# Routing counts through a DRAM bounce, wider staging for the expert results, immediate output stores, and retimed router, mask and tail work

A Trainium2 kernel in Tile, reviewed for correctness before it was run.

## The reference

~~~python
import numpy as np
import jax
import jax.numpy as jnp
def _softmax(x, axis=-1):
    return jax.nn.softmax(x, axis=axis)
def _gelu(x):
    return jax.nn.gelu(x, approximate=True)
def _silu(x):
    return jax.nn.silu(x)
def _sigmoid(x):
    return jax.nn.sigmoid(x)
def _layernorm(x, axis=-1, eps=1e-05):
    m = jnp.mean(x, axis=axis, keepdims=True)
    v = jnp.var(x, axis=axis, keepdims=True)
    return (x - m) / jnp.sqrt(v + eps)
def _scatter_add(tgt, idx, src, axis=0):
    return tgt.at[idx].add(src)
def _segment_sum(src, seg, n):
    return jax.ops.segment_sum(src, seg, n)
kernel_name = 'mk_prb_d1_jaxref_r8_c9dc63'
def setup_inputs(seed: int=0):
    np.random.seed(seed)
    _w = jnp.asarray
    def _L0_attn_setup():
        import jax, jax.numpy as jnp
        import numpy as np
        HEADS = 16
        SCALE = 8.0
        EPS = 1e-12
        def _l2norm(t):
            n = jnp.sqrt(jnp.sum(t * t, axis=-1, keepdims=True))
            return t / jnp.maximum(n, EPS)
        key = jax.random.key(seed)
        k0, k1, k2, k3, k4 = jax.random.split(key, 5)
        b, n, d = (1, 512, 128)
        w_scale = 1.0 / np.sqrt(d)
        return {'x': jax.random.normal(k0, (b, n, d), dtype=jnp.float32), 'Wq': jax.random.normal(k1, (d, d), dtype=jnp.float32) * w_scale, 'Wk': jax.random.normal(k2, (d, d), dtype=jnp.float32) * w_scale, 'Wv': jax.random.normal(k3, (d, d), dtype=jnp.float32) * w_scale, 'Wo': jax.random.normal(k4, (d, d), dtype=jnp.float32) * w_scale}
    _L0_attn_in = _L0_attn_setup()
    def _L0_ffn_setup():
        import jax, jax.numpy as jnp
        import numpy as np
        B, S, H, M, E, K = (4, 256, 128, 512, 8, 2)
        key = jax.random.key(seed)
        ks = jax.random.split(key, 6)
        x = jax.random.normal(ks[0], (B, S, H), dtype=jnp.float32)
        Wr = jax.random.normal(ks[1], (E, H), dtype=jnp.float32) * (1.0 / np.sqrt(H))
        W1 = jax.random.normal(ks[2], (E, M, H), dtype=jnp.float32) * np.sqrt(2.0 / (H + M))
        b1 = jax.random.normal(ks[3], (E, M), dtype=jnp.float32) * 1e-06
        W2 = jax.random.normal(ks[4], (E, H, M), dtype=jnp.float32) * np.sqrt(2.0 / (H + M))
        b2 = jax.random.normal(ks[5], (E, H), dtype=jnp.float32) * 1e-06
        return {'x': x, 'Wr': Wr, 'W1': W1, 'b1': b1, 'W2': W2, 'b2': b2}
    _L0_ffn_in = _L0_ffn_setup()
    _d = {'L0_attn_x': _L0_attn_in['x'], 'L0_attn_Wq': _L0_attn_in['Wq'], 'L0_attn_Wk': _L0_attn_in['Wk'], 'L0_attn_Wv': _L0_attn_in['Wv'], 'L0_attn_Wo': _L0_attn_in['Wo'], 'L0_ffn_Wr': _L0_ffn_in['Wr'], 'L0_ffn_W1': _L0_ffn_in['W1'], 'L0_ffn_b1': _L0_ffn_in['b1'], 'L0_ffn_W2': _L0_ffn_in['W2'], 'L0_ffn_b2': _L0_ffn_in['b2']}
    _x0 = _d['L0_attn_x']
    _d['L0_attn_x'] = jax.random.normal(jax.random.fold_in(jax.random.key(seed), 1), (16, 512, 128), dtype=_x0.dtype)
    del _x0
    return _d
def reference(L0_attn_x, L0_attn_Wq, L0_attn_Wk, L0_attn_Wv, L0_attn_Wo, L0_ffn_Wr, L0_ffn_W1, L0_ffn_b1, L0_ffn_W2, L0_ffn_b2):
    def _L0_attn_ref(x, Wq, Wk, Wv, Wo):
        import jax, jax.numpy as jnp
        import numpy as np
        HEADS = 16
        SCALE = 8.0
        EPS = 1e-12
        def _l2norm(t):
            n = jnp.sqrt(jnp.sum(t * t, axis=-1, keepdims=True))
            return t / jnp.maximum(n, EPS)
        b, n, d = x.shape
        h = HEADS
        dh = d // h
        def proj(W):
            y = jnp.einsum('bnd,df->bnf', x, W)
            return y.reshape(b, n, h, dh).transpose(0, 2, 1, 3)
        q, k, v = (proj(Wq), proj(Wk), proj(Wv))
        q = _l2norm(q)
        k = _l2norm(k)
        sim = jnp.einsum('bhid,bhjd->bhij', q, k) * SCALE
        mask_value = -jnp.finfo(sim.dtype).max
        causal = jnp.triu(jnp.ones((n, n), dtype=bool), 1)
        sim = jnp.where(causal, mask_value, sim)
        attn = jax.nn.softmax(sim, axis=-1)
        o = jnp.einsum('bhij,bhjd->bhid', attn, v)
        o = o.transpose(0, 2, 1, 3).reshape(b, n, d)
        return jnp.einsum('bnf,fd->bnd', o, Wo)
    def _L0_ffn_ref(x, Wr, W1, b1, W2, b2):
        import jax, jax.numpy as jnp
        import numpy as np
        B, S, H, M, E, K = (4, 256, 128, 512, 8, 2)
        logits = jnp.einsum('bsh,eh->bse', x, Wr)
        probs = jax.nn.softmax(logits, axis=-1)
        top_v, top_i = jax.lax.top_k(probs, K)
        top_v = top_v / jnp.sum(top_v, axis=-1, keepdims=True)
        out = jnp.zeros_like(x)
        for e in range(E):
            w_e = jnp.sum(jnp.where(top_i == e, top_v, 0.0), axis=-1)
            h = jnp.einsum('bsh,mh->bsm', x, W1[e]) + b1[e]
            h = jax.nn.gelu(h, approximate=False)
            y = jnp.einsum('bsm,hm->bsh', h, W2[e]) + b2[e]
            out = out + y * w_e[..., None]
        return out
    x = L0_attn_x
    xn = _layernorm(x, axis=-1)
    x = x + _L0_attn_ref(xn, L0_attn_Wq, L0_attn_Wk, L0_attn_Wv, L0_attn_Wo) + _L0_ffn_ref(xn, L0_ffn_Wr, L0_ffn_W1, L0_ffn_b1, L0_ffn_W2, L0_ffn_b2)
    return x
_drawn_inputs = setup_inputs
def setup_inputs(seed=0):
    import zlib
    import numpy as np
    out = dict(_drawn_inputs(seed))
    spreads = {}
    factors = {}
    for name, (base, spread) in spreads.items():
        noise = np.random.default_rng([zlib.crc32(name.encode()), seed]).standard_normal(out[name].shape)
        drawn = base * np.exp(spread * noise) if base else spread * noise
        out[name] = jnp.asarray(drawn.astype(out[name].dtype))
    for name, factor in factors.items():
        out[name] = (out[name] * factor).astype(out[name].dtype)
    return out
~~~

## The kernel before

This version passed the check below.

~~~python
from contextlib import ExitStack
from types import SimpleNamespace
import concourse.bass as bass
import concourse.tile as tile
from concourse import mybir
from concourse.bass import ts
from concourse.masks import make_identity
from concourse._compat import with_exitstack
F32 = mybir.dt.float32
I32 = mybir.dt.int32
AF = mybir.ActivationFunctionType
ALU = mybir.AluOpType
AX = mybir.AxisListType
PSUM = bass.MemoryType.PSUM
HEADS = 16
SCALE = 8.0
L2_EPS = 1e-12
LN_EPS = 1e-5
@with_exitstack
def attention_moe_kernel(
    ctx: ExitStack,
    tc: tile.TileContext,
    x: bass.AP,
    wq: bass.AP,
    wk: bass.AP,
    wv: bass.AP,
    wo: bass.AP,
    wrT: bass.AP,
    w1T: bass.AP,
    b1T: bass.AP,
    w2T: bass.AP,
    b2: bass.AP,
    out: bass.AP,
):
    nc = tc.nc
    B, S, D = x.shape
    E = wrT.shape[1]
    M = w1T.shape[2]
    P = 128
    NC = S // P
    NM = M // P
    DH = D // HEADS
    VW = 12
    TB = 32
    NQKV = 3 * D
    NG = 4
    GB = 4
    LAG = 2
    PAIR = 5
    PER = NG // 2 * PAIR
    T = B * S
    NT = B * NC
    BT = 2 * P
    NB = 2 * T // BT + E - 1
    NR = 3
    NFILL = -(-NB * BT // (P * NR))
    SLOTS = NFILL * P * NR
    ROW = D + 4
    FIRST = B - 2
    AHEAD = (FIRST - 1) // 2
    const = ctx.enter_context(tc.tile_pool(name="const", bufs=1))
    keep = ctx.enter_context(tc.tile_pool(name="keep", bufs=1))
    x_sb = []
    def load_x(b):
        t = keep.tile([P, NC, D], F32, tag=f"x{b}", name=f"x{b}")
        nc.sync.dma_start(t, x[b].rearrange("(c p) d -> p c d", p=P))
        x_sb.append(t)
    wall = const.tile([P, NQKV], F32, name="wall")
    wr_sb = const.tile([P, 32], F32, name="wr_sb")
    wo_sb = const.tile([P, D], F32, name="wo_sb")
    b1_sb = const.tile([P, E, NM], F32, name="b1_sb")
    nc.vector.memset(wr_sb, 0.0)
    nc.scalar.dma_start(wr_sb[:, :E], wrT)
    for n, w in enumerate((wq, wk, wv)):
        nc.scalar.dma_start(wall[:, n * D : (n + 1) * D], w)
    nc.scalar.dma_start(wo_sb, wo)
    nc.scalar.dma_start(b1_sb, b1T)
    for b in range(B):
        load_x(b)
    dram = ctx.enter_context(
        tc.tile_pool(name="dram", bufs=1, space=bass.MemoryType.DRAM)
    )
    slots = dram.tile([SLOTS, ROW], F32, name="slots")
    results = dram.tile([2 * T, D], F32, name="results")
    ident = const.tile([P, P], F32, name="ident")
    make_identity(nc, ident)
    hm4 = const.tile([P, NG, P // (NG * DH)], F32, name="hm4")
    nc.gpsimd.memset(hm4, 1.0)
    for sign, base in ((1, 0), (-1, DH - 1)):
        nc.gpsimd.affine_select(
            out=hm4,
            in_=hm4,
            compare_op=ALU.is_ge,
            fill=0.0,
            base=base,
            pattern=[[-sign * DH, NG], [-sign * NG * DH, P // (NG * DH)]],
            channel_multiplier=sign,
        )
    hmask = const.tile([P, NG], F32, name="hmask")
    nc.vector.tensor_reduce(hmask, hm4, AX.X, ALU.add)
    causal = const.tile([P, P], F32, name="causal")
    nc.gpsimd.memset(causal, 1.0)
    nc.gpsimd.affine_select(
        out=causal, in_=causal, compare_op=ALU.is_ge, fill=0.0, base=0,
        pattern=[[1, P]], channel_multiplier=-1,
    )
    tri = const.tile([P, E, E], F32, name="tri")
    nc.gpsimd.memset(tri, 1.0)
    nc.gpsimd.affine_select(
        out=tri,
        in_=tri,
        compare_op=ALU.is_gt,
        fill=0.0,
        base=0,
        pattern=[[1, E], [-1, E]],
        channel_multiplier=0,
    )
    xnT2 = [
        keep.tile([P, 2, S], F32, tag=f"xnT{b}", name=f"xnT{b}") for b in range(0, B, 2)
    ]
    xnT = [xnT2[b // 2][:, b % 2] for b in range(B)]
    pos = keep.tile([P, 2, NT], I32, name="pos")
    bexp = keep.tile([P, NB], F32, name="bexp")
    bexp_i = keep.tile([P, NB], I32, name="bexp_i")
    bias1 = keep.tile([P, NB, NM], F32, name="bias1")
    pool = lambda name, bufs, **kw: ctx.enter_context(
        tc.tile_pool(name=name, bufs=bufs, **kw)
    )
    p1 = pool("p1", 1)
    p2 = pool("p2", 2)
    sm = pool("sm", 2)
    exp_p = pool("exp_p", 4)
    ps_sim = pool("ps_sim", 3, space=PSUM)
    ps_av = pool("ps_av", 1, space=PSUM)
    ps_m = pool("ps_m", 1, space=PSUM)
    av = ps_av.tile([P, S], F32, name="av")
    nc.vector.memset(av, 0.0)
    def misc(name):
        return ps_m.tile([P, 512], F32, tag="misc", name=name)
    def SIM(name):
        return ps_sim.tile([P, 2, S], F32, tag="sim", name=name)[:, 0]
    vaugs = [
        p1.tile([P, NC, HEADS, VW], F32, tag=f"vaug{n}", name=f"vaug{n}") for n in range(2)
    ]
    rctx = ExitStack()
    rs = rctx.enter_context(tc.tile_pool(name="rs", bufs=1))
    rows_all = rs.tile([P, NT, ROW], F32, name="rows")
    rows = [rows_all[:, b * NC : (b + 1) * NC] for b in range(B)]
    lg = rs.tile([P, NT, E], F32, name="lg")
    wsel = rs.tile([P, 2, NT], F32, name="wsel")
    sels = [rs.tile([P, NT, E], F32, tag=f"sel{k}", name=f"sel{k}") for k in range(2)]
    st = rs.tile([P, NT, 6], F32, name="st")
    rstd = rs.tile([P, NT], F32, name="rstd")
    shift = rs.tile([P, NT], F32, name="shift")
    ones = rs.tile([P, P], F32, name="ones")
    upper = rs.tile([P, P], F32, name="upper")
    iota_b = rs.tile([P, NB], F32, name="iota_b")
    steps_bt = rs.tile([P, T // BT], F32, name="steps_bt")
    back_e = rs.tile([P, E], F32, name="back_e")
    def scratch(name, n):
        return rs.tile([P, NB * E], F32, tag="scratch", name=name, bufs=2)[:, :n]
    def stats(b):
        for c in range(NC):
            nc.vector.bn_stats(st[:, b * NC + c], x_sb[b][:, c])
    def newton(y, var, t, steps):
        for _ in range(steps):
            nc.vector.tensor_mul(t, y, y)
            nc.vector.tensor_mul(t, t, var)
            nc.vector.scalar_tensor_tensor(y, t, 1.5, y, ALU.add, ALU.mult)
    def guess(y, var):
        nc.vector.tensor_scalar(
            y.bitcast(I32), var.bitcast(I32), -0.5, float(0x5F3759DF), ALU.mult, ALU.add
        )
    def by_log(y, var):
        nc.scalar.activation(y, var, AF.Ln)
        nc.scalar.activation(y, y, AF.Exp, scale=-0.5)
    def refine(y, var, t, steps):
        nc.vector.tensor_single_scalar(var, var, -0.5, ALU.mult)
        newton(y, var, t, steps)
    def scales(b0, b1, root):
        cols = slice(b0 * NC, b1 * NC)
        n = (b1 - b0) * NC
        have = {}
        even, odd = st[:, cols, 1], st[:, cols, 4]
        def variance():
            dif = have["dif"] = sm.tile([P, n], F32, tag="dif", name=f"dif{b0}")
            var = have["var"] = sm.tile([P, n], F32, tag="var", name=f"var{b0}")
            nc.vector.tensor_sub(dif, even, odd)
            nc.vector.tensor_mul(var, dif, dif)
            nc.vector.scalar_tensor_tensor(
                var, var, D / 4.0, st[:, cols, 2], ALU.mult, ALU.add
            )
            nc.vector.tensor_add(var, var, st[:, cols, 5])
            nc.vector.tensor_scalar(var, var, 1.0 / D, LN_EPS, ALU.mult, ALU.add)
            if root:
                nc.scalar.activation(var, var, AF.Sqrt)
            else:
                by_log(rstd[:, cols], var)
        def shifts():
            dif = have["dif"]
            if root:
                nc.vector.reciprocal(rstd[:, cols], have["var"])
            else:
                refine(rstd[:, cols], have["var"], dif, 1)
            nc.vector.tensor_add(dif, even, odd)
            nc.vector.scalar_tensor_tensor(
                shift[:, cols], dif, -0.5, rstd[:, cols], ALU.mult, ALU.mult
            )
        return variance, shifts
    def normalise(b, engines):
        for c, engine in enumerate(engines):
            i = b * NC + c
            to, what = rows[b][:, c, :D], x_sb[b][:, c]
            by, less = rstd[:, i : i + 1], shift[:, i : i + 1]
            if engine is nc.scalar:
                nc.scalar.activation(to, what, AF.Identity, bias=less, scale=by)
            elif engine is nc.vector:
                nc.vector.tensor_scalar(to, what, by, less, ALU.mult, ALU.add)
            else:
                on_pool(nc.gpsimd.tensor_scalar, to, what, by, less, ALU.mult, ALU.add)
    def turn_x(b, bank, copy):
        for c in range(NC):
            nc.tensor.transpose(bank[:, ts(c, P)], rows[b][:, c, :D], ident)
        copy(xnT[b], bank)
    turned = {}
    def logits(b0):
        lt = misc(f"lt{b0}")
        for g in range(GB):
            nc.tensor.matmul(
                lt[32 * g : 32 * g + 32], wr_sb, xnT[b0 + g], start=True, stop=True
            )
        ltT = turned[b0] = scratch(f"ltT{b0}", S)
        nc.vector.tensor_copy(ltT, lt)
    def turn_logits(b0):
        ltT = turned.pop(b0)
        pt = misc(f"lg{b0}")
        for c in range(NC):
            nc.tensor.transpose(pt[:, ts(c, P)], ltT[:, ts(c, P)], ident)
        nc.vector.tensor_copy(
            lg[:, b0 * NC : (b0 + GB) * NC].rearrange("p (g c) e -> p c g e", g=GB),
            pt.rearrange("p (c g w) -> p c g w", g=GB, w=32)[:, :, :, :E],
        )
    def route():
        three = [P, NT, E]
        wide = lambda t: t.unsqueeze(2).to_broadcast(three)
        tops = [rs.tile([P, NT], F32, name=f"mx{k}") for k in range(2)]
        at = rs.tile([P, NT], F32, name="at")
        have = {}
        def per_expert(name):
            return scratch(name, NT * E).rearrange("p (n e) -> p n e", e=E)
        def best(k):
            seen = have["rest"] if k else lg
            nc.vector.tensor_reduce(tops[k], seen, AX.X, ALU.max)
            val = have["val"] = per_expert(f"val{k}")
            nc.vector.tensor_tensor(val, seen, wide(tops[k]), ALU.is_equal)
        def pick(k):
            val = have["val"]
            nc.vector.tensor_mul(val, val, back_e.unsqueeze(1).to_broadcast(three))
            nc.vector.tensor_reduce(at, val, AX.X, ALU.max)
        def mark(k):
            nc.vector.tensor_tensor(sels[k], have["val"], wide(at), ALU.is_equal)
            if not k:
                nc.vector.tensor_scalar(
                    rows_all[:, :, D + 1], at, -1.0, float(E), ALU.mult, ALU.add
                )
                rest = have["rest"] = per_expert("rest")
                nc.vector.scalar_tensor_tensor(
                    rest, sels[0], -3.0e38, lg, ALU.mult, ALU.add
                )
        def weights():
            pr = have["pr"] = per_expert("pr")
            nc.vector.tensor_sub(pr, lg, wide(tops[0]))
            for k in range(2):
                nc.vector.tensor_sub(wsel[:, k], tops[k], tops[0])
        def exps():
            nc.scalar.activation(have["pr"], have["pr"], AF.Exp)
            nc.scalar.activation(wsel, wsel, AF.Exp)
        def shares():
            sums = have["sums"] = rs.tile([P, NT], F32, name="sums")
            each = sums.unsqueeze(1).to_broadcast([P, 2, NT])
            nc.vector.tensor_reduce(sums, have["pr"], AX.X, ALU.add)
            nc.vector.reciprocal(sums, sums)
            nc.vector.tensor_mul(wsel, wsel, each)
        def gates():
            sums = have["sums"]
            nc.vector.tensor_add(sums, wsel[:, 0], wsel[:, 1])
            nc.vector.reciprocal(sums, sums)
            nc.vector.tensor_mul(rows_all[:, :, D + 2], wsel[:, 0], sums)
            nc.vector.tensor_sub(wsel[:, 1], wsel[:, 1], wsel[:, 0])
            nc.vector.tensor_mul(rows_all[:, :, D + 3], wsel[:, 1], sums)
        picks = [lambda f=f, k=k: f(k) for k in range(2) for f in (best, pick, mark)]
        return picks + [weights, exps, shares, gates]
    def place():
        have = {}
        def per_expert(name, n=NT):
            return scratch(name, n * E).rearrange("p (n e) -> p n e", e=E)
        def new(name, shape):
            return rs.tile(shape, F32, tag=name, name=name)
        def taken():
            both = have["both"] = per_expert("both")
            nc.vector.tensor_add(both, sels[0], sels[1])
        def count():
            counted = misc("counted")
            cnt = have["cnt"] = new("cnt", [NT, E])
            for e in range(E):
                nc.tensor.matmul(
                    counted[:NT, e : e + 1], have["both"][:, :, e], ones[:, 0:1],
                    start=True, stop=True,
                )
            nc.vector.tensor_copy(cnt, counted[:NT, :E])
        def total():
            total = misc("total")
            nc.tensor.matmul(total[:, :E], ones[:NT], have["cnt"], start=True, stop=True)
            tot = have["tot"] = new("tot", [P, E])
            nc.vector.tensor_copy(tot, total[:, :E])
        def starts():
            many = T // BT
            more = scratch("more", E * many).rearrange("p (e n) -> p e n", n=many)
            nblk, start, end = (new(n, [P, E]) for n in ("nblk", "start", "end"))
            nc.vector.tensor_tensor(
                more,
                have["tot"].unsqueeze(2).to_broadcast([P, E, many]),
                steps_bt.unsqueeze(1).to_broadcast([P, E, many]),
                ALU.is_gt,
            )
            nc.vector.tensor_reduce(nblk, more, AX.X, ALU.add)
            sq = new("sq", [P, E, E])
            nc.vector.tensor_mul(sq, tri, nblk.unsqueeze(1).to_broadcast([P, E, E]))
            nc.vector.tensor_reduce(start, sq, AX.X, ALU.add)
            nc.vector.tensor_add(end, start, nblk)
            nc.vector.tensor_single_scalar(start, start, float(BT), ALU.mult)
            have.update(start=start, end=end)
        def earlier():
            have["early"] = per_expert("early")[:NT]
            nc.vector.tensor_mul(
                have["early"],
                have["cnt"].unsqueeze(1).to_broadcast([NT, NT, E]),
                upper[:NT, :NT].unsqueeze(2).to_broadcast([NT, NT, E]),
            )
        def slot():
            ahead = misc("ahead").rearrange("p (n e) -> p n e", e=E)
            nc.tensor.matmul(ahead, upper, have["both"], start=True, stop=False)
            nc.tensor.matmul(ahead, ones[:NT], have["early"], start=False, stop=True)
            have["slot"] = per_expert("slot")
            nc.vector.tensor_add(
                have["slot"], ahead,
                have["start"].unsqueeze(1).to_broadcast([P, NT, E]),
            )
        def choose(k):
            mine = per_expert(f"mine{k}")
            at = new("slot_k", [P, NT])
            nc.vector.tensor_mul(mine, have["slot"], sels[k])
            nc.vector.tensor_reduce(at, mine, AX.X, ALU.add)
            nc.vector.tensor_copy(pos[:, k], at)
            if k:
                sends.extend(
                    lambda k=k, i=i: send(k, i) for i in range(NT) for k in range(2)
                )
        def ended():
            past = have["past"] = per_expert("past", NB)
            nc.vector.tensor_tensor(
                past,
                iota_b.unsqueeze(2).to_broadcast([P, NB, E]),
                have["end"].unsqueeze(1).to_broadcast([P, NB, E]),
                ALU.is_ge,
            )
        def owners():
            nc.vector.tensor_reduce(bexp, have["past"], AX.X, ALU.add)
            nc.vector.tensor_scalar_min(bexp, bexp, float(E - 1))
            nc.vector.tensor_copy(bexp_i, bexp)
        def own():
            have["own"] = per_expert("own", NB)
            nc.vector.tensor_tensor(
                have["own"],
                bexp.unsqueeze(2).to_broadcast([P, NB, E]),
                iota_b[:, :E].unsqueeze(1).to_broadcast([P, NB, E]),
                ALU.is_equal,
            )
        def bias(m):
            have["part"] = per_expert(f"part_m{m}", NB)
            nc.vector.tensor_mul(
                have["part"], have["own"],
                b1_sb[:, :, m].unsqueeze(1).to_broadcast([P, NB, E]),
            )
        def biased(m):
            nc.vector.tensor_reduce(bias1[:, :, m], have["part"], AX.X, ALU.add)
        return [
            taken, count, total, starts, earlier, slot, lambda: choose(0), lambda: choose(1)
        ], [ended, owners, own] + [
            lambda f=f, m=m: f(m) for m in range(NM) for f in (bias, biased)
        ]
    sends = []
    issued = [None, []]
    def on_pool(op, *args, sent=False, **kw):
        with ExitStack() as order:
            if issued[0] is not None:
                order.enter_context(tc.issue_after(issued[0].ins))
            if not sent:
                for dma in issued[1]:
                    order.enter_context(tc.issue_after(dma.ins))
            ins = op(*args, **kw)
        if sent:
            issued[1].append(ins)
        else:
            issued[:] = [ins, []]
        return ins
    def send(k, i):
        dma = on_pool(
            nc.gpsimd.indirect_dma_start,
            slots[:, :],
            bass.IndirectOffsetOnAxis(ap=pos[:, k, i : i + 1], axis=0),
            rows[i // NC][:, i % NC],
            None,
            sent=True,
        )
        apart(dma, "sent")
    def apart(ins, group):
        tc.declare_no_dep(ins.ins, group=group, reason="rows of their own")
        tc.add_to_no_dep_group(group, ins.ins)
    W1, W2, W3 = P, 2 * P, 3 * P
    stages, sums_of = [], []
    for r in range(0, NG, 2):
        stages += [
            ((r, 0, 0),), ((r, 1, 0), (r, 3, W3)), ((r, 2, 0), (r + 1, 2, W2)),
            ((r + 1, 0, 0),), ((r + 1, 1, 0), (r + 1, 3, W3)),
        ]
        n = len(stages) - PAIR
        sums_of += [
            ((n, 0),), ((n + 1, 0), (n + 1, 1)), ((n + 2, 0),),
            ((n + 3, 0), (n + 2, 1)), ((n + 4, 0), (n + 4, 1)),
        ]
    live, plan = {}, {}
    ON_DVE = (1, 4, 6, 9)
    def at_stage(t, step):
        plan.setdefault(t, []).append(step)
    def prep(b):
        t0 = PER * b
        s = live[b] = {}
        s["vaug"] = vaugs[b % 2]
        def proj(c, bank=misc):
            if not c:
                s["qkv"] = p2.tile([P, NC, NQKV], F32, tag="qkv", name=f"qkv{b}")
            pp = bank(f"proj{b}_{c}")
            nc.tensor.matmul(
                pp[:, :NQKV], xnT[b][:, ts(c, P)], wall, start=True, stop=True
            )
            nc.scalar.copy(s["qkv"][:, c], pp[:, :NQKV])
        heads = lambda t: t.rearrange("p c (h d) -> p c h d", d=DH)
        def squares(c):
            if not c:
                s["qkn"] = p1.tile([P, NC, 2 * D], F32, tag="qkn", name=f"qkn{b}")
            qk = s["qkv"][:, c, : 2 * D]
            on_pool(nc.gpsimd.tensor_mul, s["qkn"][:, c], qk, qk)
        def values(c):
            on_pool(
                nc.gpsimd.tensor_copy,
                s["vaug"][:, c : c + 2, :, 0:DH],
                heads(s["qkv"][:, c : c + 2, 2 * D : 3 * D]),
            )
        n = NC * 2 * HEADS
        def sums():
            s["ss"] = sm.tile([P, n], F32, tag="ss", name=f"ss{b}", bufs=1)
            nc.vector.tensor_reduce(
                s["ss"].rearrange("p (c h) -> p c h", c=NC), heads(s["qkn"]), AX.X, ALU.add
            )
            nc.vector.tensor_scalar_max(s["ss"], s["ss"], L2_EPS * L2_EPS)
        def root_now(meanwhile):
            s["rn"] = sm.tile([P, n], F32, tag="rn", name=f"rn{b}", bufs=1)
            nc.scalar.activation(s["ss"], s["ss"], AF.Sqrt)
            meanwhile()
            nc.vector.reciprocal(s["rn"], s["ss"])
        def root():
            s["rn"] = sm.tile([P, n], F32, tag="rn", name=f"rn{b}", bufs=1)
            (by_log if b < B - 1 else guess)(s["rn"], s["ss"])
        def root_step():
            t = sm.tile([P, n], F32, tag="t", name=f"t{b}")
            refine(s["rn"], s["ss"], t, 1 if b < B - 1 else 3)
        def scale():
            nc.vector.tensor_mul(
                heads(s["qkn"]),
                heads(s["qkv"][:, :, : 2 * D]),
                s["rn"].rearrange("p (c h) -> p c h", c=NC).unsqueeze(3).to_broadcast(
                    [P, NC, 2 * HEADS, DH]
                ),
            )
        def turn_q():
            pt = misc(f"qt{b}")
            for c in range(NC):
                nc.tensor.transpose(pt[:, ts(c, P)], s["qkn"][:, c, :D], ident)
            s["qT"] = p2.tile([P, S], F32, tag="qT", name=f"qT{b}")
            nc.vector.tensor_copy(s["qT"], pt)
        def turn_k(bank=misc):
            pt = bank(f"kt{b}")
            for c in range(NC):
                nc.tensor.transpose(pt[:, ts(c, P)], s["qkn"][:, c, D:], ident)
            s["kr"] = p1.tile([P, S], F32, tag="turned", name=f"kr{b}")
            nc.vector.tensor_copy(s["kr"], pt)
        def alone(r):
            if not r:
                s["kT"] = p2.tile([P, NG, S], F32, tag="kT", name=f"kT{b}")
            nc.vector.tensor_scalar_mul(s["kT"][:, r], s["kr"], hmask[:, r : r + 1])
        if not b:
            return SimpleNamespace(
                proj=proj, squares=squares, values=values, sums=sums, root_now=root_now,
                scale=scale, turn_q=turn_q, turn_k=turn_k, alone=alone,
            )
        times = (-18, -17, -14, -11) if b > 1 else (-11, -11, -10, -9)
        for c, t in enumerate(times):
            at_stage(t0 + t, lambda c=c: proj(c, SIM if t0 + t < 0 and c else misc))
        for t, step in (
            (-11, lambda: squares(0)), (-11, lambda: squares(1)),
            (-10 + (b == 1), lambda: squares(2)), (-9 + (b == 1), lambda: squares(3)),
            (-8, lambda: values(0)),
            (-7, lambda: values(2)), (-7, sums), (-6, root),
            (-5, root_step), (-4, scale), (-3, turn_q), (-2, turn_k),
            (-2, lambda: alone(0)), (-1, lambda: alone(1)), (0, lambda: alone(2)),
            (b != B - 1, lambda: alone(3)),
        ):
            at_stage(t0 + t, step)
    def scores(b, n):
        s = live[b]
        halves = [
            ps_sim.tile([P, 2, S], F32, tag="sim", name=f"sim{b}_{n}_{h}")
            for h in range(2)
        ]
        for r, j, col in stages[n]:
            for g in range(NG):
                group = slice(32 * g, 32 * g + 32)
                nc.tensor.matmul(
                    halves[g // 2][:, g % 2, col : col + (NC - j) * P],
                    s["kT"][group, r, ts(j, P)],
                    s["qT"][group, j * P :],
                    start=True,
                    stop=True,
                )
        ex = s[n] = exp_p.tile([P, NG, S], F32, tag="ex", name=f"ex{b}_{n}")
        for h, half in enumerate(halves):
            nc.scalar.activation(ex[:, 2 * h : 2 * h + 2], half, AF.Exp, scale=SCALE)
        cols = [col for _, _, col in stages[n]]
        step = (cols[-1] - cols[0] or S) // P
        diag = ex.rearrange("p g (j q) -> p g j q", q=P)[:, :, ::step]
        masks.append((diag, n in ON_DVE and not router and b < FIRST, step == 3))
    def mask(diag, on_dve, apart):
        many = diag.shape[2]
        if on_dve:
            nc.vector.tensor_mul(
                diag, diag,
                causal.unsqueeze(1).unsqueeze(1).to_broadcast([P, NG, many, P]),
            )
            return
        apart = apart or many == 1
        for part in [diag[:, :, i] for i in range(many)] if apart else [diag]:
            on_pool(
                nc.gpsimd.affine_select,
                out=part, in_=part, compare_op=ALU.is_ge, fill=0.0, base=0,
                pattern=[[0, NG], [1, P]] if apart else [[0, NG], [0, 2], [1, P]],
                channel_multiplier=-1,
            )
    def weigh(b, n):
        s = live[b]
        last = n % PAIR in (2, 4)
        for i, (m, part) in enumerate(sums_of[n]):
            r, j, col = stages[m][part]
            for g in range(NG):
                nc.tensor.matmul(
                    av[32 * g : 32 * g + VW, j * P :],
                    s["vaug"][:, j, NG * g + r],
                    s[m][:, g, col : col + (NC - j) * P],
                    start=(j == 0),
                    stop=last and i == len(sums_of[n]) - 1,
                )
        if last:
            if not r:
                s["mid"] = p1.tile([P, NG, S], F32, tag="mid", name=f"mid{b}")
            nc.vector.transpose(s["mid"][:, r], av)
    NB32 = S // TB
    def finish(b):
        t0 = PER * b + PER + LAG
        s = live[b]
        cols = lambda t: t.rearrange("p r (c v) -> p r c v", v=TB)
        def product(r0, r1):
            if not r0:
                s["den"] = sm.tile([P, NG, NB32], F32, tag="den", name=f"den{b}", bufs=1)
                s["o"] = p1.tile([P, NB32, NG, DH], F32, tag="o", name=f"o{b}")
            den, mid = s["den"][:, r0:r1], cols(s["mid"])[:, r0:r1]
            nc.vector.reciprocal(den, mid[:, :, :, DH])
            nc.vector.tensor_mul(
                s["o"][:, :, r0:r1],
                mid[:, :, :, :DH].rearrange("p r c d -> p c r d"),
                den.rearrange("p r c -> p c r").unsqueeze(3).to_broadcast(
                    [P, NB32, r1 - r0, DH]
                ),
            )
        def turn():
            s["oT"] = p1.tile([P, S], F32, tag="turned", name=f"oT{b}")
            nc.vector.transpose(s["oT"], s["o"].rearrange("p c r d -> p (c r d)"))
        def wout():
            po = misc(f"po{b}")
            for c in range(NC):
                nc.tensor.matmul(
                    po[:, ts(c, P)], s["oT"][:, ts(c, P)], wo_sb, start=True, stop=True
                )
            xb = x_sb[b].rearrange("p c d -> p (c d)")
            nc.vector.tensor_add(xb, po, xb)
            store(b)
            if b == B - 1:
                stored.pop(b)()
            del live[b]
        if b == B - 1:
            at_stage(t0 - PAIR, lambda: product(0, 2))
            at_stage(t0 - 1, lambda: product(2, NG))
        else:
            at_stage(t0 - 1, lambda: product(0, NG))
        for n, step in ((0, turn), (2, wout)):
            at_stage(t0 + n, step)
        if b >= FIRST:
            late.append((0, b))
    ep, late = {}, []
    def fetch(i):
        e = nc.sync.value_load(bexp_i[0:1, i : i + 1], min_val=0, max_val=E - 1)
        xg = ep["w_p"].tile([P, 2, ROW], F32, tag="xg", name=f"xg{i}")
        both = xnT2[i % AHEAD]
        w1, w2 = both[:, 0], both[:, 1].rearrange("p (m d) -> p m d", d=D)
        bb = ep["w_p"].tile([P, D], F32, tag="bb", name=f"bb{i}")
        nc.sync.dma_start(
            xg, slots[i * BT : (i + 1) * BT].rearrange("(c p) w -> p c w", p=P)
        )
        nc.sync.dma_start(w1, w1T[:, bass.ds(e, 1)].rearrange("p a m -> p (a m)"))
        nc.sync.dma_start(
            both[:, 1], w2T[:, bass.ds(e, 1)].rearrange("p a m d -> p (a m d)")
        )
        nc.sync.dma_start(bb, b2[bass.ds(e, 1)].to_broadcast([P, D]))
        return dict(xg=xg, w1=w1, w2=w2, bb=bb)
    def turn_rows(i, s):
        pt = misc(f"xgt{i}")
        for c in range(2):
            nc.tensor.transpose(pt[:, ts(c, P)], s["xg"][:, c, :D], ident)
        s["xgT"] = ep["g_p"].tile([P, BT], F32, tag="xgT", name=f"xgT{i}")
        nc.vector.tensor_copy(s["xgT"], pt[:, :BT])
        s["to"] = ep["y_p"].tile([P, 2], I32, tag="to", name=f"to{i}")
        nc.vector.scalar_tensor_tensor(
            s["to"], s["xg"][:, :, D + 1], bexp[:, i : i + 1], s["xg"][:, :, D],
            ALU.not_equal, ALU.add,
        )
        s["gate"] = ep["y_p"].tile([P, 2], F32, tag="gate", name=f"gate{i}")
        nc.vector.scalar_tensor_tensor(
            s["gate"], s["xg"][:, :, D + 1], bexp[:, i : i + 1], s["xg"][:, :, D + 3],
            ALU.not_equal, ALU.mult,
        )
        nc.vector.tensor_add(s["gate"], s["gate"], s["xg"][:, :, D + 2])
    def hidden(i, s):
        half = ps_sim.tile([P, 2, S], F32, tag="sim", name=f"ph{i}")
        ph = half.rearrange("p a (b s) -> p (a b) s", s=BT)
        for m in range(NM):
            nc.tensor.matmul(ph[:, m], s["w1"][:, ts(m, P)], s["xgT"], start=True, stop=True)
        s["gT"] = ep["g_p"].tile([P, NM, BT], F32, tag="gT", name=f"gT{i}")
        for m in range(NM):
            nc.scalar.activation(
                s["gT"][:, m], ph[:, m], AF.Gelu, bias=bias1[:, i, m : m + 1]
            )
    def mix(i, s):
        py = av.rearrange("p (c d) -> p c d", d=D)
        for c in range(2):
            for m in range(NM):
                nc.tensor.matmul(
                    py[:, c], s["gT"][:, m, ts(c, P)], s["w2"][:, m],
                    start=(m == 0), stop=(m == NM - 1),
                )
        y = ep["y_p"].tile([P, 2, D], F32, tag="y", name=f"y{i}")
        nc.vector.tensor_add(
            y, py[:, :2], s["bb"].unsqueeze(1).to_broadcast([P, 2, D])
        )
        nc.vector.tensor_mul(y, y, s["gate"].unsqueeze(2).to_broadcast([P, 2, D]))
        for c in range(2):
            apart(
                on_pool(
                    nc.gpsimd.indirect_dma_start,
                    results[:, :],
                    bass.IndirectOffsetOnAxis(ap=s["to"][:, c : c + 1], axis=0),
                    y[:, c],
                    None,
                    bounds_check=2 * T - 1,
                    oob_is_err=False,
                    sent=True,
                ),
                "results",
            )
    got = []
    def first_blocks():
        for name, bufs in (("w_p", AHEAD), ("g_p", 2), ("y_p", 6)):
            ep[name] = ctx.enter_context(tc.tile_pool(name=name, bufs=bufs))
        for i in range(AHEAD - 1):
            got.append(fetch(i))
        turn_rows(0, got[0])
    def experts():
        for i in range(NB):
            hidden(i, got[i])
            if i == NB - 1:
                scores(FIRST, 0)
                pending.append((FIRST, 0))
            else:
                turn_rows(i + 1, got[i + 1])
            if i < LAG:
                weigh(*pending.pop(0))
            else:
                mix(i - 1, got[i - 1])
            if i == LAG - 1:
                for n in range(LAG - 1):
                    mix(n, got[n])
            if i % 5 == 4 and i // 5 <= PER:
                for step in plan.pop(PER * FIRST + i // 5, []):
                    step()
            n = i + AHEAD - 1
            if n < NB:
                got.append(fetch(n))
        mix(NB - 1, got[NB - 1])
        late[:0] = [(PER * FIRST + 6, n) for n in range(FIRST)]
        bring(0)
        bring(1)
    brought = {}
    def bring(b):
        yt = ep["g_p"].tile([P, NC, 2, D], F32, tag="yt", name=f"yt{b}", bufs=3)
        nc.sync.dma_start(
            yt,
            results[2 * S * b : 2 * S * (b + 1)].rearrange(
                "(c p k) d -> p c k d", p=P, k=2
            ),
        )
        brought[b] = yt
    ready, stored = set(), {}
    def combine(b):
        if b + 2 < B:
            bring(b + 2)
        yt = brought.pop(b)
        for k in range(2):
            nc.vector.tensor_add(x_sb[b], x_sb[b], yt[:, :, k])
        store(b)
        for n in list(stored)[: 0 if b < PAIR else 1 if b + 2 < B else 4]:
            stored.pop(n)()
    def store(b):
        if b in ready:
            stored[b] = lambda: nc.sync.dma_start(
                out[b].rearrange("(c p) d -> p c d", p=P), x_sb[b]
            )
        ready.add(b)
    ctx.enter_context(
        tc.manual_schedule(
            engines={
                mybir.EngineType.PE, mybir.EngineType.SP,
                mybir.EngineType.DVE, mybir.EngineType.Activation,
            }
        )
    )
    nc.gpsimd.memset(ones, 1.0)
    nc.gpsimd.affine_select(
        out=upper, in_=ones, compare_op=ALU.is_gt, fill=0.0, base=0,
        pattern=[[1, P]], channel_multiplier=-1,
    )
    count_up = scratch("count_up", NT + NB + T // BT + E).bitcast(I32)
    first = 0
    for to, base, step, per_partition in (
        (rows_all[:, :, D], 0, 2 * P, 2), (iota_b, 0, 1, 0), (steps_bt, 0, BT, 0),
        (back_e, E, -1, 0),
    ):
        n = to.shape[1]
        count = count_up[:, first : first + n]
        nc.gpsimd.iota(
            count, pattern=[[step, n]], base=base, channel_multiplier=per_partition
        )
        nc.vector.tensor_copy(to, count)
        first += n
    spare = lg.rearrange("p n e -> p (n e)")
    nc.vector.memset(spare, 0.0)
    def keep_busy(n):
        for _ in range(n):
            nc.tensor.matmul(misc("idle"), spare[:, :P], spare, start=True, stop=True)
    keep_busy(4)
    stats(0)
    for step in scales(0, 1, True):
        step()
    fill = scratch("fill", NR * ROW).rearrange("p (r w) -> p r w", w=ROW)
    nc.gpsimd.memset(fill, 0.0)
    nc.gpsimd.memset(fill[:, :, D : D + 1], float(2 * T))
    for k in range(NFILL):
        nc.sync.dma_start(
            slots[k * P * NR : (k + 1) * P * NR].rearrange("(p r) w -> p r w", r=NR),
            fill,
        )
    for t in vaugs:
        nc.gpsimd.memset(t, 0.0)
        nc.gpsimd.memset(t[:, :, :, DH : DH + 1], 1.0)
    ACT, POOL, DVE = nc.scalar, nc.gpsimd, nc.vector
    zero = prep(0)
    normalise(0, (ACT, ACT, DVE, DVE))
    turn_x(0, SIM("xnt0"), nc.scalar.copy)
    for b in range(1, 4):
        stats(b)
    variance, shifts = scales(1, 4, True)
    for c in range(NC):
        zero.proj(c, SIM if c else misc)
        zero.squares(c)
        if c == 1:
            variance()
            stats(4)
            shifts()
    keep_busy(2)
    normalise(1, (ACT,) * NC)
    stats(5)
    stats(6)
    zero.values(0)
    zero.values(2)
    normalise(3, (POOL,) * NC)
    zero.sums()
    zero.root_now(lambda: stats(7))
    turn_x(1, SIM("xnt1"), nc.scalar.copy)
    keep_busy(2)
    normalise(2, (ACT,) * NC)
    turn_x(2, SIM("xnt2"), nc.scalar.copy)
    zero.scale()
    variance, shifts = scales(4, 8, True)
    variance()
    nc.scalar.add_instruction(
        mybir.InstLoadActFuncSet(name=nc.get_next_instruction_name(), act_func_set_id=6)
    )
    keep_busy(1)
    zero.turn_q()
    zero.turn_k(SIM)
    zero.alone(0)
    zero.alone(1)
    shifts()
    normalise(4, (POOL,) * NC)
    for t in range(3):
        at_stage(t, lambda t=t: normalise(5 + t, (ACT, POOL, POOL, POOL)))
    at_stage(0, lambda: zero.alone(2))
    at_stage(1, lambda: zero.alone(3))
    def turn(b):
        turn_x(b, misc(f"xnt{b}"), nc.vector.tensor_copy)
    side = [
        lambda step=step, b=b: step(b)
        for step, b in (
            (turn, 3), (turn, 4), (turn, 5), (turn, 6), (turn, 7), (logits, 0),
            (turn_logits, 0), (logits, 4), (turn_logits, 4), (turn, 8), (turn, 9),
            (turn, 10), (turn, 11), (logits, 8), (turn_logits, 8), (turn, 12), (turn, 13),
            (turn, 14), (turn, 15), (logits, 12), (turn_logits, 12),
        )
    ]
    variance, shifts = scales(8, B, False)
    feed = [
        [lambda b=b: stats(b) for b in range(8, 11)],
        [lambda b=b: stats(b) for b in range(11, 14)],
        [lambda b=b: stats(b) for b in range(14, B)] + [variance], [], [],
        [shifts],
    ] + [[lambda b=b: normalise(b, (ACT, POOL, POOL, POOL))] for b in range(8, B)]
    for t, steps in enumerate(feed):
        for step in steps:
            at_stage(t, step)
    (places, later) = place()
    routing = route() + places
    router = []
    for t, steps in (
        (20, (0,)), (22, (1,)), (23, (2,)), (24, (3,)), (27, (4,)), (28, (5, 10)),
        (30, (6, 11)), (31, (12, 7)), (32, (8,)), (33, (13,)), (34, (14,)), (35, (15,)),
        (36, (16,)), (37, (9,)), (38, (17,)),
    ):
        router += [(t, routing[n]) for n in steps]
    assert len(router) == len(routing)
    pending, masks = [], []
    def stage(t, b, n):
        due_masks = masks[:]
        del masks[:]
        if b is not None:
            for _ in range(2 if t % PER in (1, 5, 8) else 1):
                if sends:
                    sends.pop(0)()
            if (b, n) != (FIRST, 0):
                scores(b, n)
                pending.append((b, n))
        if side:
            side.pop(0)()
        for args in due_masks:
            mask(*args)
        if b is None or len(pending) > LAG:
            weigh(*pending.pop(0))
        due(t)
    def due(t):
        for step in plan.pop(t, []):
            step()
        while router and router[0][0] <= t:
            assert not side
            router.pop(0)[1]()
        if later and not router and t % PER in (3, 4, 8, 9):
            later.pop(0)()
        for _ in range(2 if t % PAIR == 3 else t % PER != 1):
            if late and late[0][0] <= t:
                combine(late.pop(0)[1])
    prep(1)
    for step in plan.pop(-1):
        step()
    for b in range(B):
        if b + 2 < B:
            prep(b + 2)
        finish(b)
        if b == FIRST:
            while sends:
                sends.pop(0)()
            rctx.close()
            for args in masks:
                mask(*args)
            del masks[:]
            first_blocks()
            experts()
        for n in range(PER):
            stage(PER * b + n, b, n)
    t = PER * B
    while pending:
        stage(t, None, None)
        t += 1
    while plan or late:
        due(t)
        t += 1
def kernel(**inputs):
    import numpy as np
    import concourse.bacc as bacc
    from concourse.bass_utils import run_bass_kernel_spmd
    P = 128
    w1 = np.asarray(inputs["L0_ffn_W1"])
    w2 = np.asarray(inputs["L0_ffn_W2"])
    b1 = np.asarray(inputs["L0_ffn_b1"])
    E, M, D = w1.shape
    laid_out = {
        "x": inputs["L0_attn_x"],
        "wq": inputs["L0_attn_Wq"],
        "wk": inputs["L0_attn_Wk"],
        "wv": inputs["L0_attn_Wv"],
        "wo": inputs["L0_attn_Wo"],
        "wrT": np.asarray(inputs["L0_ffn_Wr"]).T,
        "w1T": w1.transpose(2, 0, 1),
        "b1T": b1.reshape(E, M // P, P).transpose(2, 0, 1),
        "w2T": w2.reshape(E, D, M // P, P).transpose(3, 0, 2, 1),
        "b2": inputs["L0_ffn_b2"],
    }
    nc = bacc.Bacc("TRN2", target_bir_lowering=False, num_devices=1)
    arrays, args = {}, []
    for name, a in laid_out.items():
        a = np.ascontiguousarray(a)
        arrays[f"in_{name}_dram"] = a
        args.append(
            nc.dram_tensor(
                f"in_{name}_dram", a.shape, mybir.dt.from_np(a.dtype), kind="ExternalInput"
            ).ap()
        )
    shape = np.asarray(inputs["L0_attn_x"]).shape
    args.append(nc.dram_tensor("out_0_dram", shape, F32, kind="ExternalOutput").ap())
    with tile.TileContext(nc) as tc:
        attention_moe_kernel(tc, *args)
    r = run_bass_kernel_spmd(nc, [arrays], core_ids=[0])
    return r.results[0]["out_0_dram"]
~~~

## The change

The change takes work off the engines that limit the attention and MoE pipeline. Routing counts now come from one full-width matmul. Expert totals are reduced from it on the Vector engine, and the per-tile counts are turned onto partitions through a small DRAM tile. The `xnT2` tiles that no longer hold activations become scratch and, with three extra tiles, eleven landing places for expert results, so those results load ahead and outputs are stored as soon as both addends are in. Smaller edits retime the router, the log step, the sends and two masks, and add idle matmuls near the tail to keep the tensor clock up.

~~~diff
--- before.py
+++ after.py
@@ -193,10 +193,10 @@
             nc.vector.tensor_add(var, var, st[:, cols, 5])
             nc.vector.tensor_scalar(var, var, 1.0 / D, LN_EPS, ALU.mult, ALU.add)
             if root:
                 nc.scalar.activation(var, var, AF.Sqrt)
-            else:
-                by_log(rstd[:, cols], var)
+        def log():
+            by_log(rstd[:, cols], have["var"])
         def shifts():
             dif = have["dif"]
             if root:
                 nc.vector.reciprocal(rstd[:, cols], have["var"])
@@ -205,9 +205,9 @@
             nc.vector.tensor_add(dif, even, odd)
             nc.vector.scalar_tensor_tensor(
                 shift[:, cols], dif, -0.5, rstd[:, cols], ALU.mult, ALU.mult
             )
-        return variance, shifts
+        return (variance, shifts) if root else (variance, log, shifts)
     def normalise(b, engines):
         for c, engine in enumerate(engines):
             i = b * NC + c
             to, what = rows[b][:, c, :D], x_sb[b][:, c]
@@ -300,23 +300,26 @@
             both = have["both"] = per_expert("both")
             nc.vector.tensor_add(both, sels[0], sels[1])
         def count():
             counted = misc("counted")
+            nc.tensor.matmul(
+                counted, ones, have["both"].rearrange("p n e -> p (n e)"),
+                start=True, stop=True,
+            )
+            tot = have["tot"] = new("tot", [P, E])
+            nc.vector.tensor_reduce(
+                tot, counted.rearrange("p (n e) -> p e n", e=E), AX.X, ALU.add
+            )
+            nc.vector.tensor_copy(xnT2[0][0:1, 0], counted[0:1])
+            there = dram.tile([NT, E], F32, name="counts")
             cnt = have["cnt"] = new("cnt", [NT, E])
-            for e in range(E):
-                nc.tensor.matmul(
-                    counted[:NT, e : e + 1], have["both"][:, :, e], ones[:, 0:1],
-                    start=True, stop=True,
-                )
-            nc.vector.tensor_copy(cnt, counted[:NT, :E])
-        def total():
-            total = misc("total")
-            nc.tensor.matmul(total[:, :E], ones[:NT], have["cnt"], start=True, stop=True)
-            tot = have["tot"] = new("tot", [P, E])
-            nc.vector.tensor_copy(tot, total[:, :E])
+            nc.sync.dma_start(
+                there.rearrange("n e -> (n e)").unsqueeze(0), xnT2[0][0:1, 0]
+            )
+            nc.sync.dma_start(cnt, there)
         def starts():
             many = T // BT
-            more = scratch("more", E * many).rearrange("p (e n) -> p e n", n=many)
+            more = xnT2[0][:, 1, : E * many].rearrange("p (e n) -> p e n", n=many)
             nblk, start, end = (new(n, [P, E]) for n in ("nblk", "start", "end"))
             nc.vector.tensor_tensor(
                 more,
                 have["tot"].unsqueeze(2).to_broadcast([P, E, many]),
@@ -330,9 +333,9 @@
             nc.vector.tensor_add(end, start, nblk)
             nc.vector.tensor_single_scalar(start, start, float(BT), ALU.mult)
             have.update(start=start, end=end)
         def earlier():
-            have["early"] = per_expert("early")[:NT]
+            have["early"] = xnT2[0][:NT, 1].rearrange("p (n e) -> p n e", e=E)
             nc.vector.tensor_mul(
                 have["early"],
                 have["cnt"].unsqueeze(1).to_broadcast([NT, NT, E]),
                 upper[:NT, :NT].unsqueeze(2).to_broadcast([NT, NT, E]),
@@ -384,9 +387,9 @@
             )
         def biased(m):
             nc.vector.tensor_reduce(bias1[:, :, m], have["part"], AX.X, ALU.add)
         return [
-            taken, count, total, starts, earlier, slot, lambda: choose(0), lambda: choose(1)
+            taken, count, starts, earlier, slot, lambda: choose(0), lambda: choose(1)
         ], [ended, owners, own] + [
             lambda f=f, m=m: f(m) for m in range(NM) for f in (bias, biased)
         ]
     sends = []
@@ -538,9 +541,10 @@
             nc.scalar.activation(ex[:, 2 * h : 2 * h + 2], half, AF.Exp, scale=SCALE)
         cols = [col for _, _, col in stages[n]]
         step = (cols[-1] - cols[0] or S) // P
         diag = ex.rearrange("p g (j q) -> p g j q", q=P)[:, :, ::step]
-        masks.append((diag, n in ON_DVE and not router and b < FIRST, step == 3))
+        on_dve = n in ON_DVE and not router if b < FIRST else b == FIRST and n < LAG
+        masks.append((diag, on_dve, step == 3))
     def mask(diag, on_dve, apart):
         many = diag.shape[2]
         if on_dve:
             nc.vector.tensor_mul(
@@ -602,10 +606,8 @@
                 )
             xb = x_sb[b].rearrange("p c d -> p (c d)")
             nc.vector.tensor_add(xb, po, xb)
             store(b)
-            if b == B - 1:
-                stored.pop(b)()
             del live[b]
         if b == B - 1:
             at_stage(t0 - PAIR, lambda: product(0, 2))
             at_stage(t0 - 1, lambda: product(2, NG))
@@ -688,23 +690,31 @@
     got = []
     def first_blocks():
         for name, bufs in (("w_p", AHEAD), ("g_p", 2), ("y_p", 6)):
             ep[name] = ctx.enter_context(tc.tile_pool(name=name, bufs=bufs))
+        for n in (*range(AHEAD, B // 2), *((NB + k) % AHEAD for k in range(AHEAD))):
+            berths.append(xnT2[n].rearrange("p k (c d) -> p (k c) d", d=D).rearrange(
+                "p (c k) d -> p c k d", k=2
+            ))
+        for n in range(3):
+            berths.append(
+                ep["g_p"].tile([P, NC, 2, D], F32, tag=f"yt{n}", name=f"yt{n}", bufs=1)
+            )
         for i in range(AHEAD - 1):
             got.append(fetch(i))
         turn_rows(0, got[0])
     def experts():
         for i in range(NB):
             hidden(i, got[i])
-            if i == NB - 1:
-                scores(FIRST, 0)
-                pending.append((FIRST, 0))
-            else:
+            if i < NB - 1:
                 turn_rows(i + 1, got[i + 1])
             if i < LAG:
                 weigh(*pending.pop(0))
             else:
                 mix(i - 1, got[i - 1])
+            if i == NB - 1:
+                scores(FIRST, 0)
+                pending.append((FIRST, 0))
             if i == LAG - 1:
                 for n in range(LAG - 1):
                     mix(n, got[n])
             if i % 5 == 4 and i // 5 <= PER:
@@ -713,36 +723,31 @@
             n = i + AHEAD - 1
             if n < NB:
                 got.append(fetch(n))
         mix(NB - 1, got[NB - 1])
-        late[:0] = [(PER * FIRST + 6, n) for n in range(FIRST)]
-        bring(0)
-        bring(1)
-    brought = {}
+        late[:0] = [(PER * FIRST + 5, n) for n in range(FIRST)]
+        for b in range(len(berths)):
+            bring(b)
+    berths, brought = [], {}
     def bring(b):
-        yt = ep["g_p"].tile([P, NC, 2, D], F32, tag="yt", name=f"yt{b}", bufs=3)
+        yt = brought[b] = berths[b % len(berths)]
         nc.sync.dma_start(
             yt,
             results[2 * S * b : 2 * S * (b + 1)].rearrange(
                 "(c p k) d -> p c k d", p=P, k=2
             ),
         )
-        brought[b] = yt
-    ready, stored = set(), {}
+    ready = set()
     def combine(b):
-        if b + 2 < B:
-            bring(b + 2)
         yt = brought.pop(b)
         for k in range(2):
             nc.vector.tensor_add(x_sb[b], x_sb[b], yt[:, :, k])
+        if b + len(berths) < B:
+            bring(b + len(berths))
         store(b)
-        for n in list(stored)[: 0 if b < PAIR else 1 if b + 2 < B else 4]:
-            stored.pop(n)()
     def store(b):
         if b in ready:
-            stored[b] = lambda: nc.sync.dma_start(
-                out[b].rearrange("(c p) d -> p c d", p=P), x_sb[b]
-            )
+            nc.sync.dma_start(out[b].rearrange("(c p) d -> p c d", p=P), x_sb[b])
         ready.add(b)
     ctx.enter_context(
         tc.manual_schedule(
             engines={
@@ -770,11 +775,13 @@
         nc.vector.tensor_copy(to, count)
         first += n
     spare = lg.rearrange("p n e -> p (n e)")
     nc.vector.memset(spare, 0.0)
-    def keep_busy(n):
+    def keep_busy(n, what=spare):
         for _ in range(n):
-            nc.tensor.matmul(misc("idle"), spare[:, :P], spare, start=True, stop=True)
+            nc.tensor.matmul(
+                misc("idle")[:, : what.shape[1]], what[:, :P], what, start=True, stop=True
+            )
     keep_busy(4)
     stats(0)
     for step in scales(0, 1, True):
         step()
@@ -843,13 +850,13 @@
             (turn, 10), (turn, 11), (logits, 8), (turn_logits, 8), (turn, 12), (turn, 13),
             (turn, 14), (turn, 15), (logits, 12), (turn_logits, 12),
         )
     ]
-    variance, shifts = scales(8, B, False)
+    variance, log, shifts = scales(8, B, False)
     feed = [
         [lambda b=b: stats(b) for b in range(8, 11)],
         [lambda b=b: stats(b) for b in range(11, 14)],
-        [lambda b=b: stats(b) for b in range(14, B)] + [variance], [], [],
+        [lambda b=b: stats(b) for b in range(14, B)] + [variance], [], [log],
         [shifts],
     ] + [[lambda b=b: normalise(b, (ACT, POOL, POOL, POOL))] for b in range(8, B)]
     for t, steps in enumerate(feed):
         for step in steps:
@@ -858,28 +865,30 @@
     routing = route() + places
     router = []
     for t, steps in (
         (20, (0,)), (22, (1,)), (23, (2,)), (24, (3,)), (27, (4,)), (28, (5, 10)),
-        (30, (6, 11)), (31, (12, 7)), (32, (8,)), (33, (13,)), (34, (14,)), (35, (15,)),
-        (36, (16,)), (37, (9,)), (38, (17,)),
+        (29, (6,)), (30, (11,)), (31, (7,)), (32, (8,)), (33, (12,)), (34, (13,)),
+        (35, (14,)), (36, (15,)), (37, (9,)), (38, (16,)),
     ):
         router += [(t, routing[n]) for n in steps]
     assert len(router) == len(routing)
     pending, masks = [], []
     def stage(t, b, n):
         due_masks = masks[:]
         del masks[:]
         if b is not None:
-            for _ in range(2 if t % PER in (1, 5, 8) else 1):
-                if sends:
+            for _ in range(2 if t % PER in (0, 5, 8) else 1):
+                if sends and t >= 4 * PER:
                     sends.pop(0)()
             if (b, n) != (FIRST, 0):
                 scores(b, n)
                 pending.append((b, n))
         if side:
             side.pop(0)()
         for args in due_masks:
             mask(*args)
+        if b is None:
+            keep_busy(1, wall)
         if b is None or len(pending) > LAG:
             weigh(*pending.pop(0))
         due(t)
     def due(t):
@@ -887,9 +896,9 @@
             step()
         while router and router[0][0] <= t:
             assert not side
             router.pop(0)[1]()
-        if later and not router and t % PER in (3, 4, 8, 9):
+        if later and not router and t % PER in (3, 4, 8):
             later.pop(0)()
         for _ in range(2 if t % PAIR == 3 else t % PER != 1):
             if late and late[0][0] <= t:
                 combine(late.pop(0)[1])
@@ -914,8 +923,9 @@
     t = PER * B
     while pending:
         stage(t, None, None)
         t += 1
+    keep_busy(4, wall)
     while plan or late:
         due(t)
         t += 1
 def kernel(**inputs):
~~~

## The check

The check is the build for the chip, then a run in the instruction-level simulator with its race detector on. The run must end, and the outputs must be finite and agree with the reference within bounds. The ways it can end:

A. it passes
B. a data race: two accesses to the same memory (SBUF, PSUM or DRAM) that nothing orders, a PSUM bank conflict among them
C. a semaphore race: a wait that different increments can meet, or an increment or clear that is not ordered with a wait and can change what the wait sees
D. deadlock or hang: instructions wait on each other for ever, whether the build finds the cycle, the simulator stops, or the run times out
E. NaN or inf turns up in an output or on the way
F. wrong values: finite, but they differ from the reference by more than the check allows
G. a read of memory that was never written or still holds another tile's data, or an access out of bounds
H. the build refuses the kernel: no space, an operand or instruction that the hardware rules do not allow, or a check of the builder such as low-precision accumulation
I. the chip stops the program with an error

## The review, before the run

Sizes: NT=64, E=8, NB=71, AHEAD=6, FIRST=14, PER=10. `xnT2` has 8 tiles of [128, 2, 512].

**DRAM bounce in `count`.**
- `counted` is [128, 512], one PSUM bank. With `ones` as the stationary operand, every partition holds all (n, e) counts.
- `tot` reduces the "p e n" view to [P, E]. Row 0 is copied to `xnT2[0][0:1, 0]`, sent to `there` as n*8+e, and read back as [64, 8], which is the layout `cnt` had.
- Both transfers are on SP in program order, but queue order alone would not make the read safe. The Trainium skill's DMA page says two DMAs through one engine are not ordered and that the completion semaphore is needed. `there` is a tracked DRAM tile, so the second transfer gets that wait, as the reads of `slots` and `results` already do.
- No earlier line has this exact SP-write-then-SP-read shape, so it deserves the least trust.

**`xnT2[0]` as scratch.**
- It holds xnT[0] and xnT[1]. Their last readers are `proj(1)` (stages -1 to 1) and `logits(0)` (stage 5). `count` runs at stage 30.
- `more` (256 columns of half 1) is consumed by the `nblk` reduce before `early` overwrites it, both on DVE. `early` fills all 512 columns on 64 partitions before the matmul reads it. `fetch(0)` comes at FIRST.

**`scratch`, two slots.**
- `both` is taken at 28, when `rest` is dead. `pr` is taken at 29, after `mark(1)` has read `val1`.
- `starts` and `earlier` no longer take a slot. `slot` is first written after the matmuls that read `both`, and `mine0` and `mine1` share the other slot.

**Router list.** 10 + 7 = 17 steps and the schedule names indices 0 to 16 once each, so the assert holds. `taken` precedes `count`, then `starts`, `earlier`, `slot`, the choices. `gates` (37) precedes the sends.

**Later and sends.**
- The 11 `later` steps run at 38, 43, 44, 48, 53, 54, 58, 63, 64, 68 and 73, well before `rctx.close()`.
- Sends run from 40 to 139 at 13 per ten stages. That is 130 places for 128 sends, and FIRST drains any remainder.

**Berths.**
- The order is xnT2[6], [7], [5], [0], [1], [2], [3], [4], then three `yt` tiles: 11 in all.
- xnT[12..15] were last read by `proj`, at the latest at stage 139. For the others the last expert users are blocks 65 to 70, in berth order. Tile orders the loads after those reads.
- The rearranged view is [P, 4, 2, 128], as before. The pattern "p a (b s) -> p (a b) s" is already used in `hidden`.
- SBUF use is unchanged: three tags of one buffer replace one tag of three.
- `bring(b + 11)` is written after the two adds that free that berth. Loads 11 to 15 are issued at combines 0 to 4. Each `brought.pop(b)` finds its entry.

**Stores.**
- `store` runs twice per batch and the second call issues the transfer.
- Batches 0 to 13: `wout` is at 144 or earlier, combine from 145. Batch 14: 154, then 158. Batch 15: combine at 158, `wout` at 164.
- So there are 16 stores, each after both adds. No use of `stored` remains.

**Masks.** The conditional expression keeps the old rule for b < FIRST and puts (14, 0) and (14, 1) on DVE. For n=0 the view is [P, 4, 1, 128] and the broadcast matches. `weigh` follows in tracked order.

**PSUM.**
- `scores(FIRST, 0)` now follows `mix(69)`. Three sim slots suffice, because the older hidden tiles have been read by the gelus.
- `keep_busy(…, wall)` writes [128, 384] of the misc bank with start and stop set, and nobody reads it. Its waits are on earlier work, a DVE read or a matmul, so program order gives no cycle.

**Log split.** `var` is made at 2, read by `log` at 4 and rewritten by `refine` at 5. Only the root=False caller unpacks three.

**Numerics.** Counts are small integers, exact in fp32. Masks multiply finite exponentials by 0 or 1.

Chances: A 88, B 3, C 1, D 2, E 1, F 2, G 1, H 2, I 0.
Forecast: A.

## The result

The version passed the check. It also gave the right result on a Trainium2 chip.

## Which parts matter

Each of these was run through the same check:

- the change without its part at lines 197 to 318 (from `else:`) of the kernel before: was refused by the build ("ValueError: not enough values to unpack (expected 3, got 2) /   line 962, in kernel: attention_moe_kernel(tc, *args) /   line 851, in attention_moe_kernel: variance, log, shifts = scales(8, B, False)")

## Why

The check passed with the race detector on, and the chip gave the right result. The orderings below are read from the code.

**The counts through DRAM.** `count` writes `there` with one SP transfer and reads it back with `nc.sync.dma_start(cnt, there)`. Sharing the SP queue does not order the second transfer's read after the first one's write. The order comes from `there` being a tile of the `dram` pool, so the read back depends on the write and must wait for its completion. The staging row `xnT2[0][0:1, 0]` is likewise ordered after the DVE copy out of `counted`. A write and a read that Tile does not track would have needed their order written by hand (not run).

**The numbers in `counted`.** With `ones` as the stationary operand, every partition holds the sum over tokens for each (n, e). The view `"p (n e) -> p e n"` reduces over n, which is the total per expert. Row 0 read back as [64, 8] is the layout the old `cnt` had. Reading that row as (e n) would give wrong totals or counts that stay finite (not run).

**Scratch inside `xnT2[0]`.** Its activations are last read by `proj(1)` at stages -1 to 1 and by `logits(0)` at stage 5. `count` runs at stage 30. `more` and `early` share half 1, but `nblk` has consumed `more` before the multiply in `earlier` writes, and both are DVE work. The first weights arrive there only with `fetch(0)`, at FIRST.

**The result berths.** There are eleven, from `xnT2` tiles 6, 7, 5, 0, 1, 2, 3, 4 and three `yt` tiles. Tiles 0 to 5 were last used for weights by blocks 65 to 70, so each load depends on that block's matmuls.

`berths[(b + 11) % 11]` is the berth of batch b itself. The new `combine` therefore calls `bring(b + len(berths))` after both adds. The old code called its `bring` first. In that position the load of batch b + 11 would come before the adds in code order, and the adds would read the wrong batch: finite wrong values, and no race (not run).

**Stores.** `store` issues its transfer on the second call for a batch. Batches 0 to 13 have `wout` by step 144 and `combine` from 145. Batch 14 has 154 and 158. Batch 15 has `combine` at 158 and `wout` at 164. Whichever addend comes second triggers the store, so no separate `stored` queue is needed.

**Router and sends.** The 17 indices 0 to 16 appear once each, with `count` at 30, `starts` at 33, `earlier` at 34 and `slot` at 35. `gates` at 37 precedes the first send at stage 40. Stages 40 to 139 give 130 places for 128 sends, so the drain at FIRST finds none left.

**Idle matmuls in the tail.** They read `wall`, a tile of `const`. The default operand `spare` is a view of `lg` in the `rs` pool, which `rctx.close()` ends at FIRST. A tail call left on that default would use a tile of a pool already closed (not run).

**The split of `variance` and `log`.** `by_log` reads `have["var"]` at stage 4, before `refine` rewrites it at stage 5. The one leave-out run restored the two-value return, along with the old `count`, `total` and `more`, while its caller still unpacked three, and the build stopped with "not enough values to unpack (expected 3, got 2)". That shows the two ends must change together and nothing about ordering or numbers.

The evidence does not isolate any single edge, and no run shows whether the retiming gained speed.

## On a chip

A simulator pass with the race detector on shows order in that run, and values under the simulator's own timing. It leaves open how two DMAs through one queue really overlap, which the Trainium skill's DMA page says is not in order without the completion semaphore. The chip run shown gave the right result, so the values came back right in that run, which does not by itself prove the order; what the idle matmuls do to the tensor clock is a question of time that no run shown answers.

## The review in hindsight

The forecast was right. The deciding step was the treatment of the DRAM bounce: the review did not accept the SP queue's order as enough and rested the read on `there` being a tracked DRAM tile. The other heavy step was the berths, where it named the last users of each `xnT2` tile and noted that `bring(b + 11)` "is written after the two adds that free that berth". The store steps it counted also agree with the code.

One sentence needs a qualification: "No earlier line has this exact SP-write-then-SP-read shape". The fill loop writes `slots` from SP with `nc.sync.dma_start`, and `fetch` later reads `slots` from SP. Indirect sends named over all of `slots` come between, so the wait may be carried by them and the shape is not exactly the same, but rows no send targets hold what the SP write put there until the SP read. The version before had passed with that, which is some support for the bounce and not proof of it.

The review also did not say that bringing the next batch before the adds, as the old `combine` did, would now reload the very berth about to be read.

## What to carry to other kernels

When data goes out to DRAM and comes back on the same queue, look for the dependency that makes the read wait for the write's completion; the Trainium skill's DMA page says the queue alone does not order them. When a buffer ring changes size or a prefetch moves, work out which slot the prefetch index lands on and check that its last reader stands earlier in code order. When a helper's return changes shape, check every caller, as the build error of the leave-out run shows.
